# A change to a kernel

A Trainium2 kernel in Tile for eight cores. Each change is traced through the code before it is run; then its result is given, and at the end why.

## The reference

~~~python
import numpy as np
import jax
import jax.numpy as jnp
def _softmax(x, axis=-1):
    return jax.nn.softmax(x, axis=axis)
def _gelu(x):
    return jax.nn.gelu(x, approximate=True)
def _silu(x):
    return jax.nn.silu(x)
def _sigmoid(x):
    return jax.nn.sigmoid(x)
def _layernorm(x, axis=-1, eps=1e-05):
    m = jnp.mean(x, axis=axis, keepdims=True)
    v = jnp.var(x, axis=axis, keepdims=True)
    return (x - m) / jnp.sqrt(v + eps)
def _scatter_add(tgt, idx, src, axis=0):
    return tgt.at[idx].add(src)
def _segment_sum(src, seg, n):
    return jax.ops.segment_sum(src, seg, n)
kernel_name = 'mk_sandwich_d1_jaxref_r8_28b76e'
def setup_float32(seed: int=0):
    np.random.seed(seed)
    _w = jnp.asarray
    def _L0_attn_setup():
        import jax, jax.numpy as jnp
        import numpy as np
        N_HEAD = 32
        ROPE_BASE = 10000.0
        def _rope_cos_sin(T, n_elem, dtype):
            theta = 1.0 / ROPE_BASE ** (jnp.arange(0, n_elem, 2, dtype=dtype) / n_elem)
            seq_idx = jnp.arange(T, dtype=dtype)
            idx_theta = jnp.outer(seq_idx, theta)
            idx_theta2 = jnp.concatenate([idx_theta, idx_theta], axis=-1)
            return (jnp.cos(idx_theta2), jnp.sin(idx_theta2))
        def _apply_rope(x, cos, sin):
            d2 = x.shape[-1] // 2
            rot = jnp.concatenate([-x[..., d2:], x[..., :d2]], axis=-1)
            return x * cos + rot * sin
        key = jax.random.key(0)
        k1, k2, k3, k4 = jax.random.split(key, 4)
        B, T, C = (1, 256, 512)
        s_in = 1.0 / np.sqrt(C)
        return {'x': jax.random.normal(k1, (B, T, C), jnp.float32), 'w_attn': jax.random.normal(k2, (3 * C, C), jnp.float32) * s_in, 'w_proj': jax.random.normal(k3, (C, C), jnp.float32) * s_in, 'adapter_wte': jax.random.normal(k4, (10, C), jnp.float32), 'gating': jnp.ones((1,), jnp.float32)}
    _L0_attn_in = _L0_attn_setup()
    def _L0_ffn_setup():
        import jax, jax.numpy as jnp
        import numpy as np
        D = 512
        F = 1376
        B, S = (4, 256)
        key = jax.random.key(0)
        k_x, k_g, k_u, k_d = jax.random.split(key, 4)
        scale = 0.02
        return {'x': jax.random.normal(k_x, (B, S, D), dtype=jnp.float32), 'W_gate': jax.random.normal(k_g, (F, D), dtype=jnp.float32) * scale, 'W_up': jax.random.normal(k_u, (F, D), dtype=jnp.float32) * scale, 'W_down': jax.random.normal(k_d, (D, F), dtype=jnp.float32) * scale}
    _L0_ffn_in = _L0_ffn_setup()
    _d = {'L0_attn_x': _L0_attn_in['x'], 'L0_attn_w_attn': _L0_attn_in['w_attn'], 'L0_attn_w_proj': _L0_attn_in['w_proj'], 'L0_attn_adapter_wte': _L0_attn_in['adapter_wte'], 'L0_attn_gating': _L0_attn_in['gating'], 'L0_ffn_W_gate': _L0_ffn_in['W_gate'], 'L0_ffn_W_up': _L0_ffn_in['W_up'], 'L0_ffn_W_down': _L0_ffn_in['W_down']}
    _x0 = _d['L0_attn_x']
    _d['L0_attn_x'] = jax.random.normal(jax.random.fold_in(jax.random.key(0), 1), (2, 1024, 512), dtype=_x0.dtype)
    del _x0
    return _d
def reference_float32(L0_attn_x, L0_attn_w_attn, L0_attn_w_proj, L0_attn_adapter_wte, L0_attn_gating, L0_ffn_W_gate, L0_ffn_W_up, L0_ffn_W_down):
    def _L0_attn_ref(x, w_attn, w_proj, adapter_wte, gating):
        import jax, jax.numpy as jnp
        import numpy as np
        N_HEAD = 32
        ROPE_BASE = 10000.0
        def _rope_cos_sin(T, n_elem, dtype):
            theta = 1.0 / ROPE_BASE ** (jnp.arange(0, n_elem, 2, dtype=dtype) / n_elem)
            seq_idx = jnp.arange(T, dtype=dtype)
            idx_theta = jnp.outer(seq_idx, theta)
            idx_theta2 = jnp.concatenate([idx_theta, idx_theta], axis=-1)
            return (jnp.cos(idx_theta2), jnp.sin(idx_theta2))
        def _apply_rope(x, cos, sin):
            d2 = x.shape[-1] // 2
            rot = jnp.concatenate([-x[..., d2:], x[..., :d2]], axis=-1)
            return x * cos + rot * sin
        B, T, C = x.shape
        H = N_HEAD
        hd = C // H
        qkv = jnp.einsum('btc,oc->bto', x, w_attn)
        q, k, v = jnp.split(qkv, 3, axis=-1)
        q = q.reshape(B, T, H, hd).transpose(0, 2, 1, 3)
        k = k.reshape(B, T, H, hd).transpose(0, 2, 1, 3)
        v = v.reshape(B, T, H, hd).transpose(0, 2, 1, 3)
        cos, sin = _rope_cos_sin(T, hd, x.dtype)
        q = _apply_rope(q, cos, sin)
        k = _apply_rope(k, cos, sin)
        scores = jnp.einsum('bhqd,bhkd->bhqk', q, k) / jnp.sqrt(jnp.asarray(hd, x.dtype))
        causal = jnp.tril(jnp.ones((T, T), bool))
        scores = jnp.where(causal, scores, jnp.asarray(-jnp.inf, x.dtype))
        attn = jax.nn.softmax(scores, axis=-1)
        y = jnp.einsum('bhqk,bhkd->bhqd', attn, v)
        aT = adapter_wte.shape[0]
        prefix = adapter_wte[None]
        aqkv = jnp.einsum('btc,oc->bto', prefix, w_attn)
        _, ak, av = jnp.split(aqkv, 3, axis=-1)
        ak = ak.reshape(1, aT, H, hd).transpose(0, 2, 1, 3)
        av = av.reshape(1, aT, H, hd).transpose(0, 2, 1, 3)
        ascores = jnp.einsum('bhqd,xhkd->bhqk', q, ak) / jnp.sqrt(jnp.asarray(C, x.dtype))
        ascores = gating[0] * jax.nn.softmax(ascores.astype(jnp.float32), axis=-1).astype(q.dtype)
        y = y + jnp.einsum('bhqk,xhkd->bhqd', ascores, av)
        y = y.transpose(0, 2, 1, 3).reshape(B, T, C)
        return jnp.einsum('btc,oc->bto', y, w_proj)
    def _L0_ffn_ref(x, W_gate, W_up, W_down):
        import jax, jax.numpy as jnp
        import numpy as np
        D = 512
        F = 1376
        B, S = (4, 256)
        out_shape = x.shape[:-1] + (W_down.shape[0],)
        xt = x.reshape(-1, x.shape[-1])
        up = xt @ W_up.T
        gate = jax.nn.silu(xt @ W_gate.T)
        y = gate * up @ W_down.T
        return y.reshape(out_shape)
    x = L0_attn_x
    x = x + _layernorm(_L0_attn_ref(_layernorm(x, axis=-1), L0_attn_w_attn, L0_attn_w_proj, L0_attn_adapter_wte, L0_attn_gating), axis=-1)
    x = x + _layernorm(_L0_ffn_ref(_layernorm(x, axis=-1), L0_ffn_W_gate, L0_ffn_W_up, L0_ffn_W_down), axis=-1)
    return x
_drawn_inputs = setup_float32
def setup_float32(seed=0):
    import zlib
    import numpy as np
    out = dict(_drawn_inputs(seed))
    spreads = {}
    factors = {}
    for name, (base, spread) in spreads.items():
        noise = np.random.default_rng([zlib.crc32(name.encode()), seed]).standard_normal(out[name].shape)
        drawn = base * np.exp(spread * noise) if base else spread * noise
        out[name] = jnp.asarray(drawn.astype(out[name].dtype))
    for name, factor in factors.items():
        out[name] = (out[name] * factor).astype(out[name].dtype)
    return out
def setup_inputs():
    return {k: jnp.asarray(v).astype(jnp.bfloat16) for k, v in setup_float32(0).items()}
def reference(**inputs):
    out = reference_float32(**{k: v.astype(jnp.float32) for k, v in inputs.items()})
    return jax.tree.map(lambda v: v.astype(jnp.bfloat16), out)
~~~

## The kernel

This version passes the check below.

~~~python
from contextlib import ExitStack
import numpy as np
import ml_dtypes
import concourse.bass as bass
from concourse import mybir
BF = mybir.dt.bfloat16
F32 = mybir.dt.float32
ACTF = mybir.ActivationFunctionType
ALU = mybir.AluOpType
AX = mybir.AxisListType
T = 1024
C = 512
HD = 16
NH = 8
AT = 10
FH = 688
EXCH = [(0, 512), (512, 512)]
GQ = 256
def input_shard_spec():
    return {
        "L0_attn_w_proj": (("core_a", "core_b", "hbm"), None),
        "L0_ffn_W_gate": ("core_a", ("core_b", "hbm")),
        "L0_ffn_W_up": ("core_a", ("core_b", "hbm")),
        "L0_ffn_W_down": (("core_a", "core_b", "hbm"), None),
    }
def _constants():
    bf = ml_dtypes.bfloat16
    theta = 1.0 / 10000.0 ** (np.arange(0, HD, 2, dtype=np.float32) / HD)
    ang = np.outer(np.arange(T, dtype=np.float32), theta)
    ang = np.concatenate([ang, ang], axis=1).T
    cos = np.tile(np.cos(ang), (NH, 1)).astype(bf)
    sin = np.tile(np.sin(ang), (NH, 1)).astype(bf)
    rot = np.zeros((128, 128), np.float32)
    for h in range(NH):
        for d in range(8):
            rot[h * HD + d + 8, h * HD + d] = -1.0
            rot[h * HD + d, h * HD + d + 8] = 1.0
    p = np.arange(128)
    pos = p // HD
    head = 4 * (pos // 2 % 2) + 2 * (pos // 4) + pos % 2
    small = np.zeros((128, 32), np.float32)
    for m in range(4):
        small[:, 24 + m] = pos % 4 == m
    for h in range(NH):
        small[:, 8 + h] = head == h
        small[:80, 16 + h] = p[:80] // AT == h
    small[:, 2] = 1e-5
    small[:, 3] = -0.5
    sq = np.concatenate([np.eye(128), rot], axis=1).astype(bf)
    return np.concatenate([cos, sin], axis=1), sq, small
def kernel(tc, ins, outs):
    nc = tc.nc
    pid = nc.partition_id()
    batch = pid // 4
    hg = pid % 4
    trig_np, sq_np, small_np = _constants()
    trig_d = nc.inline_tensor(trig_np, name="trig")
    sq_d = nc.inline_tensor(sq_np, name="sqc")
    small_d = nc.inline_tensor(small_np, name="smallc")
    x = ins["L0_attn_x"]
    w_attn = ins["L0_attn_w_attn"]
    w_proj = ins["L0_attn_w_proj"]
    wte = ins["L0_attn_adapter_wte"]
    gating = ins["L0_attn_gating"]
    Wg = ins["L0_ffn_W_gate"]
    Wu = ins["L0_ffn_W_up"]
    Wd = ins["L0_ffn_W_down"]
    out = outs[0]
    groups = [list(range(8))]
    V, G, A, PE = nc.vector, nc.gpsimd, nc.scalar, nc.tensor
    ET = mybir.EngineType
    st = ExitStack()
    with st:
        cst = st.enter_context(tc.sbuf_pool(name="cst", bufs=1))
        wk = st.enter_context(tc.sbuf_pool(name="wk", bufs=2))
        pS = st.enter_context(tc.psum_pool(name="pS", bufs=2))
        pY = st.enter_context(tc.psum_pool(name="pY", bufs=1))
        pM = st.enter_context(tc.psum_pool(name="pM", bufs=3))
        st.enter_context(tc.manual_schedule(engines={ET.PE, ET.Activation, ET.DVE, ET.SP, ET.Pool}))
        def ctile(shape, dt, name):
            return cst.tile(shape, dt, name=name)
        xres = [ctile([128, C], BF, f"xres{e}") for e in range(2)]
        def load_x(e, eng):
            eng.dma_start(out=xres[e][:], in_=x[:, bass.ds(pid * 64 + 512 * e, 64), :])
        def load_w(i, eng):
            rows = w_attn[bass.ds(hg * 128 + i * C, 128), :]
            eng.dma_start(out=wat[:, i, :], in_=rows)
        sq = ctile([128, 256], BF, "sq")
        small = ctile([128, 32], F32, "small")
        wat = ctile([128, 3, C], BF, "wat")
        trig = ctile([128, 2, T], BF, "trig")
        trig_src = trig_d[:, :].rearrange("p (a t) -> p a t", a=2)
        wte8 = ctile([80, C], BF, "wte8")
        gt = ctile([80, 1], BF, "gt")
        wpn = ctile([64, C], BF, "wpn")
        wdn = ctile([64, 2 * FH], BF, "wdn")
        wdl = ctile([64, 96], BF, "wdl")
        wgu = ctile([128, 2, 6, 128], BF, "wgu")
        load_x(0, nc.sync)
        nc.scalar.dma_start(out=sq[:], in_=sq_d[:, :])
        load_w(0, nc.scalar)
        load_x(1, nc.sync)
        load_w(1, nc.scalar)
        load_w(2, nc.sync)
        nc.gpsimd.dma_start(out=small[:], in_=small_d[:, :])
        nc.scalar.dma_start(out=trig[:, :, 0:512], in_=trig_src[:, :, 0:512])
        nc.sync.dma_start(out=wpn[:], in_=w_proj[:, :])
        nc.sync.dma_start(out=wdn[:], in_=Wd[:, :])
        nc.sync.dma_start(out=wdl[:].rearrange("p (a f) -> p a f", a=2),
                          in_=Wd[:, :].rearrange("p (a f) -> p a f", a=2)[:, :, 640:688])
        for i, w in enumerate((Wg, Wu)):
            nc.sync.dma_start(out=wgu[:, i, 0:5, :], in_=w[0:640, :].rearrange("(t p) c -> p t c", p=128))
            nc.sync.dma_start(out=wgu[0:48, i, 5, :], in_=w[640:688, :])
        nc.sync.dma_start(out=trig[:, :, 512:T], in_=trig_src[:, :, 512:T])
        nc.gpsimd.dma_start(out=wte8[:], in_=wte[None, :, :].broadcast_to([NH, AT, C]))
        nc.gpsimd.dma_start(out=gt[:], in_=gating[None, :].broadcast_to([80, 1]))
        xTr = [ctile([128, 8, 4, 64], BF, f"xTr{e}") for e in range(2)]
        wpdall = ctile([128, 8, 15, 64], BF, "wpdall")
        wgall = ctile([128, 8, 2, FH], BF, "wgall")
        rcs = [ctile([128, 8, nq // 8], BF, f"rc{e}") for e, (q0, nq) in enumerate(EXCH)]
        oalls = [ctile([nq // 4, 8, C], BF, f"oall{e}") for e, (q0, nq) in enumerate(EXCH)]
        shared = [t[:] for t in xTr + [wpdall, wgall] + rcs + oalls]
        cx = st.enter_context(tc.collective(replica_groups=groups, shared_outs=shared, sems=len(shared)))
        sems = dict(zip([ap.tensor.name for ap in shared], cx.sems))
        incs = {}
        def send(dst, dst_ap, src, **pattern):
            k = dst[:].tensor.name
            incs[k] = cx.remote_dma_broadcast_einops(dst_ap, src, remote_sem=sems[k], **pattern)
        def arrive(dst):
            k = dst[:].tensor.name
            cx.wait_inc(sems[k], incs[k], acquire=[dst[:]])
        A2A = dict(rearrange="R p (S t) -> S p R t")
        AG = dict(repeat="R p f -> S p R f")
        ident = sq[:, 0:128]
        rotT = sq[:, 128:256]
        mhalf = small[:, 3:4]
        wm = ctile([128, 256], BF, "wm")
        V.memset(wm[:], 0.0)
        zero = ctile([128, 128], BF, "zero")
        G.memset(zero[:], 0.0)
        va = ctile([128, 8, NH, 32], BF, "va")
        G.memset(va[:], 1.0)
        wpd = ctile([128, 15, 64], BF, "wpd")
        V.memset(wpd[96:128, 14, :], 0.0)
        junk = ctile([128, 8], BF, "junk")
        A.activation(junk[:], wm[:, 0:8], ACTF.Exp)
        ps = pM.tile([128, 256], F32, name="ps_warm", tag="m")
        for i in range(20):
            PE.matmul(ps[:], wm[:, 0:128], wm[:], start=True, stop=True)
        def warm(k, n=256):
            ps = pM.tile([128, 256], F32, name="ps_warm", tag="m")
            for i in range(k):
                PE.matmul(ps[:, 0:n], wm[:, 0:128], wm[:, 0:n], start=True, stop=True)
        def rstd_of(rs, var, n, p=128):
            V.tensor_scalar(rs, var, 1e-5, None, ALU.add)
            G.tensor_tensor(rs, rs, mhalf[0:p, :].broadcast_to([p, n]), ALU.pow)
        waT = ctile([128, 3, 4, 128], BF, "waT")
        def attn_weight(i):
            ps = pM.tile([128, 4, 128], BF, name="ps_wa", tag="m")
            for cc in range(4):
                o = ps[:, cc, :]
                if i < 2:
                    o = o.rearrange("p (r h e) -> p h r e", r=2, h=2)
                PE.transpose(o, wat[:, i, cc * 128:(cc + 1) * 128], ident)
            A.copy(waT[:, i, :, :], ps[:])
        xTs = [ctile([128, 2, 4, 4, 64], BF, f"xTs{e}") for e in range(2)]
        qk = ctile([128, 2, T], BF, "qk")
        kT = ctile([128, 4, T], BF, "kT")
        def stat_rows(src, n):
            s6 = wk.tile([128, 6], F32, name="s6", bufs=4)
            mv = wk.tile([128, 2], F32, name="mvt", bufs=4)
            rs = wk.tile([128, 1], F32, name="rst", bufs=4)
            V.bn_stats(s6[0:n, :], src)
            V.bn_aggr(mv[0:n, :], s6[0:n, :])
            rstd_of(rs[0:n, :], mv[0:n, 1:2], 1, n)
            return mv, rs
        def tokens(e, mv, rs):
            xn = wk.tile([128, C], BF, name="xn")
            V.tensor_scalar(xn[:], xres[e][:], mv[:, 0:1], rs[:], ALU.subtract, ALU.mult)
            for b in range(2):
                ps = pM.tile([128, 4, 64], BF, name="ps_xt", tag="m")
                for cc in range(4):
                    PE.transpose(ps[:, cc, :], xn[64 * b:64 * b + 64, cc * 128:(cc + 1) * 128],
                                 ident[64 * b:64 * b + 64, 64 * b:64 * b + 64])
                (A.copy if b else V.tensor_copy)(
                    xTs[e][:, b, :, :, :], ps[:, None, :, :].broadcast_to([128, 4, 4, 64]))
            send(xTr[e], xTr[e][:].rearrange("p r a t -> p r (a t)"), xTs[e][:].rearrange("p b s a t -> p (b s a t)"),
                 **A2A)
        def quarter(qt, act=False):
            copy = A.copy if act else V.tensor_copy
            xr, r0 = xTr[qt // 2], 4 * (qt % 2)
            sl = slice(qt * 256, qt * 256 + 256)
            ps = pM.tile([128, 2, 256], F32, name="ps_qk", tag="m")
            for i in range(2):
                for cc in range(4):
                    PE.matmul(ps[:, i, :], waT[:, i, cc, :], xr[:, r0:r0 + 4, cc, :], start=cc == 0, stop=cc == 3)
            yield
            raw = wk.tile([128, 2, 256], BF, name="raw")
            copy(raw[:], ps[:])
            t1 = wk.tile([128, 2, 256], BF, name="t1")
            t2 = wk.tile([128, 2, 256], BF, name="t2")
            V.tensor_tensor(t1[:], raw[:], trig[:, 0:1, sl].broadcast_to([128, 2, 256]), ALU.mult)
            yield
            ps = pM.tile([128, 2, 256], F32, name="ps_rot", tag="m")
            PE.matmul(ps[:].rearrange("p i t -> p (i t)"), rotT, raw[:].rearrange("p i t -> p (i t)"), start=True,
                      stop=True)
            yield
            V.tensor_tensor(t2[:], ps[:], trig[:, 1:2, sl].broadcast_to([128, 2, 256]), ALU.mult)
            V.tensor_tensor(qk[:, :, sl], t1[:], t2[:], ALU.add)
            for m in range(4):
                V.tensor_scalar(kT[:, m, sl], qk[:, 1, sl], small[:, 24 + m:25 + m], None, ALU.mult)
            yield
            ps = pM.tile([128, 2, NH, HD], F32, name="ps_v", tag="m")
            for t in range(2):
                for cc in range(4):
                    for b in range(2):
                        PE.matmul(ps[64 * b:64 * b + 64, t, :, :], xr[:, r0 + 2 * t + b, cc, :], waT[:, 2, cc, :],
                                  start=cc == 0, stop=cc == 3)
            yield
            copy(va[:, qt * 2:qt * 2 + 2, :, 0:HD], ps[:])
            yield
        akb = ctile([128, NH, AT], BF, "akb")
        avb = ctile([80, NH, 32], BF, "avb")
        def adapter():
            wteT = ctile([128, 4, 80], BF, "wteT")
            ps = pM.tile([128, 4, 80], BF, name="ps_wte", tag="m")
            for cc in range(4):
                PE.transpose(ps[:, cc, :], wte8[:, cc * 128:(cc + 1) * 128], ident[0:80, 0:80])
            A.copy(wteT[:], ps[:])
            hmg = ctile([80, NH], F32, "hmg")
            V.tensor_scalar(hmg[:], small[0:80, 16:24], gt[:], None, ALU.mult)
            G.memset(avb[:], 0.0)
            V.tensor_copy(avb[:, :, HD], small[0:80, 16:24])
            ps = pM.tile([128, 512], F32, name="ps_ak", tag="m")
            for cc in range(4):
                PE.matmul(ps[:, 0:AT], waT[:, 1, cc, :], wteT[:, cc, 0:AT], start=cc == 0, stop=cc == 3)
            V.tensor_tensor(akb[:], ps[:, None, 0:AT].broadcast_to([128, NH, AT]),
                            small[:, 8:16].unsqueeze(2).broadcast_to([128, NH, AT]), ALU.mult)
            ps = pM.tile([128, 512], F32, name="ps_av", tag="m")
            for cc in range(4):
                PE.matmul(ps[0:80, 0:128], wteT[:, cc, :], waT[:, 2, cc, :], start=cc == 0, stop=cc == 3)
            V.tensor_tensor(avb[:, :, 0:HD], ps[0:80, 0:128].rearrange("p (h d) -> p h d", h=NH),
                            hmg[:].unsqueeze(2).broadcast_to([80, NH, HD]), ALU.mult)
        wgT = ctile([128, 2, FH], BF, "wgT")
        wgl = ctile([128, 4, 2, 2, 48], BF, "wgl")
        def chunk_in(c):
            if c < 10:
                f0 = (c // 5) * FH + (c % 5) * 128
                return wdn[:, f0:f0 + 128]
            return wdl[:]
        def wpd_part():
            ps = pM.tile([128, 16, 64], BF, name="ps_wpd", tag="m")
            for cc in range(4):
                PE.transpose(ps[:, cc, :], wpn[:, cc * 128:(cc + 1) * 128], ident[0:64, 0:64])
            for c in range(11):
                np_ = 128 if c < 10 else 96
                PE.transpose(ps[0:np_, 4 + c, :], chunk_in(c), ident[0:64, 0:64])
            V.tensor_copy(wpd[:, 0:14, :], ps[:, 0:14, :])
            V.tensor_copy(wpd[0:96, 14, :], ps[0:96, 14, :])
            send(wpdall, wpdall[:].rearrange("p r a b -> p r (a b)"), wpd[:].rearrange("p a b -> p (a b)"), **AG)
        def wgu_part():
            for i in range(2):
                ps = pM.tile([128, FH], BF, name="ps_wg", tag="m")
                for c in range(6):
                    k = 128 if c < 5 else 48
                    PE.transpose(ps[:, c * 128:c * 128 + k], wgu[0:k, i, c, :], ident[0:k, 0:k])
                (A.copy if i else V.tensor_copy)(wgT[:, i, :], ps[:])
                yield
            send(wgall, wgall[:].rearrange("p r a b -> p r (a b)"), wgT[:].rearrange("p a b -> p (a b)"), **AG)
            yield
        def ffn_arrive():
            arrive(wpdall)
            arrive(wgall)
            G.tensor_copy(wgl[:].rearrange("p g u b f -> p (g u) b f"),
                          wgall[:, :, :, 640:688].rearrange("p (b g) u f -> p (g u) b f", b=2))
        yTs = [ctile([128, nq], BF, f"yT{e}") for e, (q0, nq) in enumerate(EXCH)]
        ycur = {}
        def width(g, j):
            return GQ if j <= 2 * g else 128
        def scores(g, j, hf):
            n = width(g, j)
            qs = g * GQ + GQ - n
            s = pS.tile([128, 2, 2, 256], F32, name="s")
            for eo in range(2):
                for r in range(2):
                    rr = 64 * r
                    PE.matmul(s[:, r, eo, 0:n], kT[rr:rr + 64, 2 * hf + eo, j * 128:(j + 1) * 128],
                              qk[rr:rr + 64, 0, qs:qs + n], start=eo == 0, stop=True, skip_group_check=True)
            return s
        def expo(g, j, hf, s):
            n = width(g, j)
            pt = wk.tile([128, 4, 256], BF, name="pt", bufs=6)
            A.activation(pt[:, :, 0:n], s[:, :, :, 0:n].rearrange("p a b n -> p (a b) n"), ACTF.Exp, scale=0.25)
            if j >= 2 * g:
                d = pt[:, :, 0:128]
                G.affine_select(d, d, pattern=[[0, 4], [1, 128]], compare_op=ALU.is_ge, fill=0.0, base=0,
                                channel_multiplier=-1)
            return pt
        def adapter_part(g):
            sa = pM.tile([128, 512], F32, name="sa", tag="m")
            PE.matmul(sa[0:80, 0:GQ], akb[:], qk[:, 0, g * GQ:g * GQ + GQ], start=True, stop=True)
            pa = wk.tile([80, GQ], BF, name="pa")
            A.activation(pa[:], sa[0:80, 0:GQ], ACTF.Exp, scale=float(1.0 / np.sqrt(C)))
            yield
            ya = pM.tile([128, 2, GQ], F32, name="ya", tag="m")
            for hf in range(2):
                for r in range(4):
                    PE.matmul(ya[32 * r:32 * r + 32, hf, :], avb[:, 4 * hf + r, :], pa[:], start=hf == 0, stop=True,
                              skip_group_check=True)
            yield
            V.tensor_copy(yraw[g][:, 1, :, :], ya[:])
            yield
        def av(g, j, hf, pt):
            n = width(g, j)
            if j == 0 and hf == 0:
                ycur[g] = pY.tile([128, 2, GQ], F32, name="y")
            y = ycur[g]
            for r in range(4):
                PE.matmul(y[32 * r:32 * r + 32, hf, GQ - n:GQ], va[:, j, 4 * hf + r, :], pt[:, r, 0:n],
                          start=j == 0 and hf == 0, stop=True, skip_group_check=True)
        yraw = {}
        def finish_y(g):
            q0 = g * GQ
            raw = yraw.pop(g)
            yp = pM.tile([128, 32, 32], BF, name="yp", tag="m")
            for u in range(2):
                for a in range(2):
                    for eo in range(2):
                        k = 4 * (4 * u + 2 * a + eo)
                        PE.transpose(yp[:, k:k + 4, :].rearrange("p r d -> p (r d)"),
                                     raw[:, a, eo, u * 128:u * 128 + 128], ident)
            rd = wk.tile([128, 32], F32, name="rd")
            yn = wk.tile([128, 2, 2, 8, HD], BF, name="yn")
            V.reciprocal(rd[:], yp[:, :, HD])
            V.tensor_tensor(yn[:].rearrange("p u a h d -> p (u a h) d"), yp[:, :, 0:HD],
                            rd[:].unsqueeze(2).broadcast_to([128, 32, HD]), ALU.mult)
            yy = wk.tile([128, 2, 8, HD], BF, name="yy")
            V.tensor_tensor(yy[:], yn[:, :, 0, :, :], yn[:, :, 1, :, :], ALU.add)
            yield
            ps = pM.tile([128, 2, 128], BF, name="ps_yt", tag="m")
            for u in range(2):
                PE.transpose(ps[:, u, :], yy[:, u, :, :].rearrange("p h d -> p (h d)"), ident)
            for e, (e0, nq) in enumerate(EXCH):
                if e0 <= q0 < e0 + nq:
                    V.tensor_copy(yTs[e][:, q0 - e0:q0 - e0 + GQ], ps[:].rearrange("p u n -> p (u n)"))
                    if q0 + GQ == e0 + nq:
                        send(rcs[e], rcs[e][:], yTs[e][:], **A2A)
                        tails.append(layer_tail(e))
            yield
        def layer_tail(e):
            q0, nq = EXCH[e]
            t = nq // 8
            n = 2 * t
            fin = e == 1
            if not fin:
                yield
                yield
                ffn_arrive()
            arrive(rcs[e])
            rc = rcs[e]
            ps = pM.tile([128, 512], F32, name="ps_pr", tag="m")
            for cc in range(4):
                for b in range(2):
                    PE.matmul(ps[b * t:(b + 1) * t, :], rc[:, 4 * b + cc, :], wpdall[:, :, cc, :],
                              start=cc == 0, stop=cc == 3)
            mv, rs = stat_rows(ps[0:n, :], n)
            yield
            x1 = wk.tile([128, C], F32, name="x1")
            V.scalar_tensor_tensor(x1[:], ps[:], rs[:], xres[e][:], ALU.mult, ALU.add)
            shift = wk.tile([128, 1], F32, name="shift")
            V.tensor_tensor(shift[:], mv[:, 0:1], rs[:], ALU.mult)
            mv, rs = stat_rows(x1[0:n, :], n)
            yield
            x1s = wk.tile([128, C], F32, name="x1s")
            G.tensor_tensor(x1s[:], x1[:], shift[:].broadcast_to([128, C]), ALU.subtract)
            yield
            xm = wk.tile([128, C], BF, name="xm")
            V.tensor_scalar(xm[0:n, :], x1[0:n, :], mv[0:n, 0:1], rs[0:n, :], ALU.subtract, ALU.mult)
            yield
            ps = pM.tile([128, 4, 128], BF, name="ps_xt2", tag="m")
            for cc in range(4):
                PE.transpose(ps[:, cc, 0:n], xm[0:n, cc * 128:(cc + 1) * 128], ident[0:n, 0:n])
            x2T = wk.tile([128, 4, 128], BF, name="x2T")
            V.tensor_copy(x2T[:, :, 0:n], ps[:, :, 0:n])
            yield
            hT = wk.tile([128, 11, 128], BF, name="hT")
            def gate_up(c0, ps, gus=(0, 1)):
                ncn = min(2, 11 - c0)
                np_ = 128 if c0 < 10 else 96
                for gu in gus:
                    for ci in range(ncn):
                        c = c0 + ci
                        for cc in range(4):
                            if c < 10:
                                f0 = (c % 5) * 128
                                lhs = wgall[:, cc + 4 * (c // 5), gu, f0:f0 + 128]
                            else:
                                lhs = wgl[:, cc, gu, :, :].rearrange("p b f -> p (b f)")
                            PE.matmul(ps[0:np_, gu, ci, 0:n], lhs, x2T[:, cc, 0:n], start=cc == 0, stop=cc == 3)
            def silu(c0, ps):
                ncn = min(2, 11 - c0)
                np_ = 128 if c0 < 10 else 96
                sg = wk.tile([128, 2, 128], F32, name="sg")
                A.activation(sg[0:np_, 0:ncn, 0:n], ps[0:np_, 0, 0:ncn, 0:n], ACTF.Silu)
                V.tensor_tensor(hT[0:np_, c0:c0 + ncn, 0:n], sg[0:np_, 0:ncn, 0:n], ps[0:np_, 1, 0:ncn, 0:n], ALU.mult)
            def silu_act(c0, ps):
                ncn = min(2, 11 - c0)
                np_ = 128 if c0 < 10 else 96
                th = wk.tile([128, 2, 128], BF, name="th")
                A.activation(th[0:np_, 0:ncn, 0:n], ps[0:np_, 0, 0:ncn, 0:n], ACTF.Tanh, scale=0.5)
                return th
            def silu_dve(c0, ps, th):
                ncn = min(2, 11 - c0)
                np_ = 128 if c0 < 10 else 96
                sg = wk.tile([128, 2, 128], F32, name="sg")
                V.scalar_tensor_tensor(sg[0:np_, 0:ncn, 0:n], th[0:np_, 0:ncn, 0:n], 1.0, ps[0:np_, 0, 0:ncn, 0:n],
                                       ALU.add, ALU.mult)
                V.scalar_tensor_tensor(hT[0:np_, c0:c0 + ncn, 0:n], sg[0:np_, 0:ncn, 0:n], 0.5,
                                       ps[0:np_, 1, 0:ncn, 0:n], ALU.mult, ALU.mult)
            def down(c0, ps):
                for c in range(c0, min(11, c0 + 2)):
                    np_ = 128 if c < 10 else 96
                    PE.matmul(ps[0:n, :], hT[0:np_, c, 0:n], wpdall[0:np_, :, 4 + c, :], start=c == 0, stop=c == 10)
            def gu_tile():
                return pM.tile([128, 2, 2, 128], F32, name="ps_gu", tag="m")
            if fin:
                pd = pY.tile([128, 512], F32, name="y")
                for c0 in range(0, 14, 2):
                    if c0 < 11:
                        pg = gu_tile()
                        gate_up(c0, pg)
                        silu(c0, pg)
                    if c0 >= 4:
                        down(c0 - 4, pd)
                down(10, pd)
                ps = pd
            else:
                old = None
                for c0 in range(0, 11, 2):
                    pg = gu_tile()
                    gate_up(c0, pg, (0,))
                    if old:
                        silu_dve(*old)
                    yield
                    gate_up(c0, pg, (1,))
                    old = (c0, pg, silu_act(c0, pg))
                    yield
                silu_dve(*old)
                yield
                ps = pM.tile([128, 512], F32, name="ps_dn", tag="m")
                for c0 in range(0, 11, 2):
                    down(c0, ps)
                    yield
            mv, rs = stat_rows(ps[0:n, :], n)
            yield
            fn = wk.tile([128, C], F32, name="fn")
            V.tensor_scalar(fn[0:n, :], ps[0:n, :], mv[0:n, 0:1], rs[0:n, :], ALU.subtract, ALU.mult)
            ot = ctile([n, C], BF, f"ot{e}")
            V.tensor_tensor(ot[:], fn[0:n, :], x1s[0:n, :], ALU.add)
            oall = oalls[e]
            send(oall, oall[:], ot[:], **AG)
            yield
            yield
            arrive(oall)
            for b in range(2):
                nc.sync.dma_start(out=out[b, q0:q0 + nq, :].rearrange("(s i) c -> i s c", s=8),
                                  in_=oall[b * t:(b + 1) * t, :, :])
            yield
        mv0, rs0 = stat_rows(xres[0][:], 128)
        attn_weight(0)
        mv1, rs1 = stat_rows(xres[1][:], 128)
        warm(6)
        tokens(0, mv0, rs0)
        attn_weight(1)
        warm(4)
        tokens(1, mv1, rs1)
        attn_weight(2)
        wpd_part()
        warm(7)
        arrive(xTr[0])
        for _ in quarter(0, True):
            pass
        chunks = [(g, j, hf) for g in range(4) for j in range(2 * g + 2) for hf in range(2)]
        first = {g: chunks.index((g, 0, 0)) for g in range(4)}
        last = {g: max(i for i, c in enumerate(chunks) if c[0] == g) for g in range(4)}
        ready = {0}
        def rest():
            yield from quarter(1)
            ready.add(1)
            arrive(xTr[1])
            yield from wgu_part()
            for qt in range(2, 4):
                yield from quarter(qt)
                ready.add(qt)
        adq, fins, tails, base = [], [], [], [rest()]
        def step(q):
            while q:
                try:
                    next(q[0])
                    return True
                except StopIteration:
                    q.pop(0)
            return False
        def begin(g):
            yraw[g] = wk.tile([128, 2, 2, GQ], BF, name="yraw")
            adq.append(adapter_part(g))
        def ahead(i):
            if i >= len(chunks):
                return
            g = chunks[i][0]
            if i == first[g] and g:
                while g not in ready:
                    step(base)
                begin(g)
            ss[i] = scores(*chunks[i])
        def late(k):
            if k < 0:
                return
            g, j, hf = chunks[k]
            av(g, j, hf, pts.pop(k))
            if k == last[g]:
                V.tensor_copy(yraw[g][:, 0, :, :], ycur.pop(g)[:])
                fins.append(finish_y(g))
        ss, pts = {}, {}
        ahead(0)
        pts[0] = expo(*chunks[0], ss.pop(0))
        adapter()
        begin(0)
        for i in range(0, len(chunks) + 2, 2):
            ahead(i + 1)
            if i and i < len(chunks):
                pts[i] = expo(*chunks[i], ss.pop(i))
            late(i - 2)
            late(i - 1)
            if i + 1 < len(chunks):
                ahead(i + 2)
                pts[i + 1] = expo(*chunks[i + 1], ss.pop(i + 1))
            if ycur:
                y = list(ycur.values())[0]
                PE.matmul(y[:, 0, :], zero[:], wm[:], start=False, stop=True, skip_group_check=True)
            step(adq)
            step(fins)
            step(tails)
            if not (step(base) and step(base)):
                step(tails)
        while step(fins) or step(tails):
            pass
~~~

## The check

Each version is built for the chip and then run in the instruction-level simulator with its race detector on. The run must end, and the outputs must be finite and agree with the reference within bounds. A version can fail by a data race, a semaphore race, a deadlock, NaN or inf, wrong values, a read of memory that it has not written, or a refusal by the build. The simulator fills memory that was never written with NaN and refuses most reads of bytes that still belong to an earlier tile. Tile gives a tile its slot at its first write; tiles of one tag take their slots in the order in which the code first writes them, while other ready work may be reordered; a deadlock over slots is found when the kernel is built.

## Change 1, to the kernel above

~~~diff
--- before.py
+++ after.py
@@ -336,7 +336,7 @@
                             rd[:].unsqueeze(2).broadcast_to([128, 32, HD]), ALU.mult)
             yy = wk.tile([128, 2, 8, HD], BF, name="yy")
             V.tensor_tensor(yy[:], yn[:, :, 0, :, :], yn[:, :, 1, :, :], ALU.add)
-            yield
+            yield 1
             ps = pM.tile([128, 2, 128], BF, name="ps_yt", tag="m")
             for u in range(2):
                 PE.transpose(ps[:, u, :], yy[:, u, :, :].rearrange("p h d -> p (h d)"), ident)
@@ -353,8 +353,7 @@
             n = 2 * t
             fin = e == 1
             if not fin:
-                yield
-                yield
+                yield 2
                 ffn_arrive()
             arrive(rcs[e])
             rc = rcs[e]
@@ -364,25 +363,24 @@
                     PE.matmul(ps[b * t:(b + 1) * t, :], rc[:, 4 * b + cc, :], wpdall[:, :, cc, :],
                               start=cc == 0, stop=cc == 3)
             mv, rs = stat_rows(ps[0:n, :], n)
-            yield
+            yield 1
             x1 = wk.tile([128, C], F32, name="x1")
             V.scalar_tensor_tensor(x1[:], ps[:], rs[:], xres[e][:], ALU.mult, ALU.add)
             shift = wk.tile([128, 1], F32, name="shift")
             V.tensor_tensor(shift[:], mv[:, 0:1], rs[:], ALU.mult)
             mv, rs = stat_rows(x1[0:n, :], n)
-            yield
+            yield 1
             x1s = wk.tile([128, C], F32, name="x1s")
             G.tensor_tensor(x1s[:], x1[:], shift[:].broadcast_to([128, C]), ALU.subtract)
-            yield
             xm = wk.tile([128, C], BF, name="xm")
             V.tensor_scalar(xm[0:n, :], x1[0:n, :], mv[0:n, 0:1], rs[0:n, :], ALU.subtract, ALU.mult)
-            yield
+            yield 1
             ps = pM.tile([128, 4, 128], BF, name="ps_xt2", tag="m")
             for cc in range(4):
                 PE.transpose(ps[:, cc, 0:n], xm[0:n, cc * 128:(cc + 1) * 128], ident[0:n, 0:n])
             x2T = wk.tile([128, 4, 128], BF, name="x2T")
             V.tensor_copy(x2T[:, :, 0:n], ps[:, :, 0:n])
-            yield
+            yield 1
             hT = wk.tile([128, 11, 128], BF, name="hT")
             def gate_up(c0, ps, gus=(0, 1)):
                 ncn = min(2, 11 - c0)
@@ -459,8 +457,7 @@
             V.tensor_tensor(ot[:], fn[0:n, :], x1s[0:n, :], ALU.add)
             oall = oalls[e]
             send(oall, oall[:], ot[:], **AG)
-            yield
-            yield
+            yield 3
             arrive(oall)
             for b in range(2):
                 nc.sync.dma_start(out=out[b, q0:q0 + nq, :].rearrange("(s i) c -> i s c", s=8),
@@ -476,30 +473,38 @@
         tokens(1, mv1, rs1)
         attn_weight(2)
         wpd_part()
-        warm(7)
+        adapter()
+        warm(2)
         arrive(xTr[0])
-        for _ in quarter(0, True):
-            pass
+        q01 = [quarter(0, True), quarter(1, True)]
+        for i in range(6):
+            for q in q01:
+                next(q)
+        wgp = wgu_part()
+        next(wgp)
+        next(wgp)
+        next(wgp)
         chunks = [(g, j, hf) for g in range(4) for j in range(2 * g + 2) for hf in range(2)]
         first = {g: chunks.index((g, 0, 0)) for g in range(4)}
         last = {g: max(i for i, c in enumerate(chunks) if c[0] == g) for g in range(4)}
-        ready = {0}
+        ready = {0, 1}
         def rest():
-            yield from quarter(1)
-            ready.add(1)
             arrive(xTr[1])
-            yield from wgu_part()
             for qt in range(2, 4):
                 yield from quarter(qt)
                 ready.add(qt)
         adq, fins, tails, base = [], [], [], [rest()]
+        now = [0]
+        held = {}
         def step(q):
             while q:
+                if held.get(id(q[0]), 0) > now[0]:
+                    return False
                 try:
-                    next(q[0])
+                    held[id(q[0])] = now[0] + (next(q[0]) or 0)
                     return True
                 except StopIteration:
-                    q.pop(0)
+                    held.pop(id(q.pop(0)), None)
             return False
         def begin(g):
             yraw[g] = wk.tile([128, 2, 2, GQ], BF, name="yraw")
@@ -524,7 +529,6 @@
         ss, pts = {}, {}
         ahead(0)
         pts[0] = expo(*chunks[0], ss.pop(0))
-        adapter()
         begin(0)
         for i in range(0, len(chunks) + 2, 2):
             ahead(i + 1)
@@ -543,5 +547,8 @@
             step(tails)
             if not (step(base) and step(base)):
                 step(tails)
-        while step(fins) or step(tails):
-            pass
+            now[0] += 1
+        while fins or tails:
+            now[0] += 4
+            if not step(fins):
+                step(tails)
~~~

### Trace

1. The diff, in order.
 - `finish_y`: `yield` becomes `yield 1`. No buffer is touched.
 - `layer_tail`: two leading yields become `yield 2`, several yields become `yield 1`, the yield between `x1s` and `xm` goes, and the two after the `oall` send become `yield 3`.
 - Prologue: `adapter()` moves before `arrive(xTr[0])`, and `warm(7)` becomes `warm(2)`. Touches tag `m`, `akb`, `avb`, `wteT`, `hmg`.
 - Quarters 0 and 1 run in lockstep, both with ACT copies; then `wgu_part` is driven by three `next` calls. Touches `m`, `raw`/`t1`/`t2`, `qk`, `kT`, `va`, `wgT`, `wgall`.
 - `ready = {0, 1}`; `rest()` loses quarter 1 and `wgu_part`.
 - `step` gains `held`/`now`; the main loop increments `now[0]`; the drain loop adds 4 and alternates.

2. Does `adapter()` read anything not yet written? It reads `wte8`, `gt`, `small`, `ident` (DMAs queued at the top) and `waT[:, 1]`, `waT[:, 2]`. `attn_weight(1)` and `attn_weight(2)` precede it in the text. `G.memset(avb[:], 0.0)` comes before both V writes to `avb`. It uses nothing from `xTr`. Its `m` tiles `ps_wte`, `ps_ak`, `ps_av` are each drained by A or V in the same call. The move closes.

3. Lockstep quarters: how many trips? `quarter` has six yields: after qk, `t1`, rot, kT, v and va. `range(6)` with one `next` each reaches the sixth yield, past `copy(va[...])`. No work remains after it and no StopIteration is raised. Both use `xTr[0]`, with r0=0 and r0=4, and `sl` 0:256 and 256:512; `trig[:, :, 0:512]` is the early DMA. `va` rows 0:2 and 2:4. All are in range and covered by `arrive(xTr[0])`.

4. Can tag `m` (3 slots) lock in the lockstep? First writes run qk0, qk1, rot0, rot1, v0, v1. qk0 and qk1 are freed by the ACT copies to `raw`, which need only the qk matmuls and two `raw` slots. rot0 may take the third slot; rot1 needs one freed by those copies. Each rot is freed by its V multiply into `t2`, each v by the ACT `va` copy. No release sits behind an instruction needing a later tile. `raw`, `t1` and `t2` have `bufs=2` and exactly two are alive; quarter 2's come after their last reads. No cycle.

5. `wgu_part`: three `next` calls give i=0 (V copy), i=1 (A copy), then the send and the third yield. The send is therefore issued. `ps_wg` has 688 bf16 = 1376 bytes, under one bank; its last slice is 640:688 from `wgu[0:48, i, 5, :]`, which has its own DMA. Send order stays xTr0, xTr1, wpdall, wgall, rc0; `arrive(xTr[1])` now follows the wgall send instead of preceding it. Every core runs the same text and issues both xTr sends before any arrive, so no cross-core cycle. `incs[k]` is set before each `arrive` reads it, and each destination has its own semaphore.

6. `rest()`: does something read a quarter too early? Groups 0 and 1 need tokens 0:512, done up front. `first` is 0, 4, 12, 24. Base takes two nexts per iteration; `ready.add(2)` is on the 7th, during i=6. `ahead(12)` is called at i=10, after ten nexts. `ready.add(3)` comes on the 13th, at i=12; `ahead(24)` is at i=22. Base yields None, so its hold is never above `now`, and `while g not in ready` cannot spin. `arrive(xTr[1])` is the first thing base does, at i=0, before quarter 2's matmuls.

7. `step` with holds: can a stale id hold the wrong generator? `held.pop(id(q.pop(0)), None)` removes the entry while the object is still alive, so a later generator with the same address starts clean. Live generators have distinct ids. This closes.

8. Schedule of the tails by hand. `late(11)` is at i=12, so `finish_y(1)` runs its first part there and, held one iteration, its second at i=14 (now=7). It sends rc0 and appends tail 0, which runs to `yield 2` and is held to now=9, i=18. There `ffn_arrive`, `arrive(rcs[0])` and `ps_pr` run. i=20 gives `x1`, i=22 `x1s` and `xm`, i=24 `ps_xt2`. Gate/up starts at i=26; the tail takes two steps per iteration until i=40, and the drain loop finishes it.

9. Could `m` exceed its slots in that new alignment? At i=24 the adapter's `ya` for group 3 is first written and stays live to i=26. `yp` of `finish_y(2)` and `ps_xt2` follow, each drained by V in its own step. At i=26 V copies `ya` first (`step(adq)` precedes `step(tails)`), then `ps_yt` is drained, then `ps_gu` begins. With base finished, at most `old` and new `ps_gu` plus a transient are live. `silu_dve(*old)` frees the old one and depends on no matmul of the new one. At i=22 `sa` is drained by ACT in its step, and `ps_pr` (written i=18) is freed by V at i=20. Earlier, at i=2, `ya` meets quarter 2's `ps_rot` only. At i=40 `ps_dn` or `ps_gu` meets `yp`, again transient. No wait is circular.

10. Removed yield between `x1s` and `xm`: both read `x1`, and the second `mv`, `rs` come from the `stat_rows` on `x1` in the previous step. `shift` is already computed from the earlier `mv` and `rs` before they are rebound. The values are unchanged. The four-slot `mvt`/`rst`/`s6` tags see three uses per tail in FIFO order.

11. `yraw` (two slots): begun at the start and at i=2, 10, 22; popped by `finish_y` at i=4, 12, 24, 40. When the third is begun, group 0's is already read. `adq` at i=4 writes `yraw[0][:, 1]` before `step(fins)` in the same trip; for groups 2 and 3, the adapter steps end well before the pop.

12. Drain loop: `now[0] += 4` exceeds the largest hold, 3, so every head runs. `finish_y(3)` sends rc1 and appends tail 1 behind tail 0; exhausted heads are popped, so `fins or tails` becomes false. Tail 0 reaches `arrive(oall)` after its own send on every core. Tail 1's `pd` takes the single `y` slot after `V.tensor_copy(yraw[3][:, 0, :, :], ...)`, already issued at i=40. It ends.

13. Weighing: the riskiest new access is the paired quarters sharing three `m` slots and two `raw` slots, closed by `copy(raw[:], ps[:])`, which waits on nothing later. The changed arrival order closes with symmetric sends. No fault was found; the version is expected to pass.

Verdict before the run: it passes the check (chance of passing: 88 in 100).

### Result

The version passed the check.

## Why change 1 passed

A near version gave wrong values:

~~~text
AssertionError: relative error 7.829718e-01 > 2e-2
assert 0.7829717920474033 < 0.02
~~~

From that version to this one:

~~~diff
--- before.py
+++ after.py
@@ -478,5 +478,5 @@
         arrive(xTr[0])
         q01 = [quarter(0, True), quarter(1, True)]
-        for i in range(5):
+        for i in range(6):
             for q in q01:
                 next(q)
~~~

The place most easily broken is the hand-driven pair of quarters. `quarter` has six yields, and the last work, `copy(va[:, qt * 2:qt * 2 + 2, :, 0:HD], ps[:])`, stands between the fifth and the sixth. The old code exhausted quarter 0 with `for _ in quarter(0, True)` in the prologue and quarter 1 with `yield from quarter(1)` inside `rest()`, so no count mattered. The new code counts its `next` calls, and nothing resumes `q01` afterwards, so `for i in range(6):` alone makes the copy get issued.

The near version differs only in `range(5)`. Both generators stop after the V matmuls. `va[:, 0:4, :, 0:HD]` then keeps the 1.0 of `G.memset(va[:], 1.0)`, since quarters 0 and 1 fill rows 0 to 3. `qk` and `kT` are complete, because they are written before the fourth yield. `av` therefore reads initialised, finite data and averages ones in place of V for the first 512 tokens. That fits the message: no NaN and no refused read, only a relative error of 0.78 against 2e-2. The rule comes from the code: a generator does only the work before the yield at which it is abandoned.

The rest holds as well. `arrive(xTr[1])` still precedes the reads of `xTr[1]` in quarters 2 and 3, and a declared arrival by itself holds no engine, so moving it blocks no engine.

On a chip. No chip run of this version is shown, and a pass in the simulator leaves that open.

The trace in hindsight. The forecast was right. Step 3 decided it: it counted six yields against `range(6)` and placed the `va` copy before the sixth, the very line that the near version loses. Recounted: `first` is 0, 4, 12, 24; the seventh base step falls at i=6 and the thirteenth at i=12; tail 0 is held until i=18 and starts gate/up at i=26. All agree with the code. Two remarks are inexact. Step 7 says that the entry is removed while the object is still alive: in `held.pop(id(q.pop(0)), None)` the list's reference, the only one to the generator, is gone once `id` returns, and the reuse is safe because no generator is created before `held.pop` runs. Step 1 says that the drain loop alternates: `if not step(fins):` serves `fins` first and steps `tails` only when that returns False. The pass settles the doubts of steps 4 and 9 over the three `m` slots, and that of step 12 over the end of the drain loop. Step 13 ranked the slot sharing as riskiest; the near version shows the trip count to be at least as fragile.

To carry over. Where a change replaces exhausting a generator by a fixed number of `next` calls, count its yields and find which writes stand before the last one. Then check what a later reader would find in the buffer if that write were missing: here a memset of 1.0 would make the loss silent except in the values.
